# A change to a kernel

A Trainium2 kernel in raw Bass. Each change is traced through the code before it is run; then its result is given, and at the end why.

## The inputs

From the reference program:

~~~python
kernel_name = 'mk_prb_d2_jaxref_r4_c920f0'
~~~

The reference program's inputs, by name, type and shape:

~~~text
L0_attn_x: float32 [8, 512, 256]
L0_attn_W_in: float32 [1024, 256]
L0_attn_conv_w: float32 [512, 1, 4]
L0_attn_conv_b: float32 [512]
L0_attn_W_xproj: float32 [48, 512]
L0_attn_W_dt: float32 [512, 16]
L0_attn_b_dt: float32 [512]
L0_attn_A_log: float32 [512, 16]
L0_attn_D_param: float32 [512]
L0_attn_W_out: float32 [256, 512]
L0_ffn_w_gate: float32 [704, 256]
L0_ffn_w_up: float32 [704, 256]
L0_ffn_w_down: float32 [256, 704]
L1_attn_w_qkv: float32 [768, 256]
L1_attn_b_qkv: float32 [768]
L1_attn_w_out: float32 [256, 256]
L1_attn_b_out: float32 [256]
L1_ffn_wqkv: float32 [2, 256, 1536]
L1_ffn_q_scale: float32 [2, 64]
L1_ffn_k_scale: float32 [2, 64]
L1_ffn_wo: float32 [2, 512, 256]
L1_ffn_ln_g: float32 [2, 256]
L1_ffn_ln_b: float32 [2, 256]
L1_ffn_w1: float32 [2, 256, 1364]
L1_ffn_b1: float32 [2, 1364]
L1_ffn_w2: float32 [2, 682, 256]
L1_ffn_b2: float32 [2, 256]
~~~

## The kernel

This version passes the check below. Parts that the changes do not touch are left out, as marked.

~~~python
from contextlib import ExitStack
import numpy as np
import concourse.bass as bass
from concourse import mybir
ALU = mybir.AluOpType
ACT = mybir.ActivationFunctionType
F32 = mybir.dt.float32
BF16 = mybir.dt.bfloat16
U32 = mybir.dt.uint32
AX = mybir.AxisListType
P = 128
EXPONENT = 0x7F800000
# ... lines 13 to 17 left out
    def at(self, it, k):
        assert 0 <= k <= self.per, (k, self.per)
        return it * self.per + k + 1
def seed(eng, sems, ahead=()):
# ... lines 22 to 25 left out
        self.sem, self.s, self.eng, self.it, self.k = sem, sem.s, eng, 0, 0
    def turn(self, it):
        self.it, self.k = it, 0
    def at(self, k):
        return self.sem.at(self.it, k)
# ... lines 31 to 80 left out
def mamba_and_fp4_ffn(nc, io, W, x1_dram, bc_dram, NB):
    T, D, DI, NS, R, I = 512, 256, 512, 16, 16, 704
    TT, DC, IC = T // P, D // P, DI // P
# ... lines 84 to 115 left out
    with ExitStack() as ctx:
# ... lines 117 to 162 left out
        ps_t = ctx.enter_context(nc.psum_tensor("ps_t", [P, 512], F32))
# ... lines 164 to 168 left out
        s_w = ctx.enter_context(nc.semaphore("a_weights"))
# ... lines 170 to 172 left out
        DOWN_BANKS = [dA[:, 1, 0, :], dA[:, 1, 1, :], dA[:, 0, 1, :]]
        X_BANKS = [ps_p[:, 0, :], ps_p[:, 1, :], dA[:, 0, 0, :], dA[:, 0, 1, :]]
        DT_BANKS = [ps_t[:, :], ps_y[:, :], dA[:, 0, 0, :]]
        Z_BANKS = [ps_p[:, 1, :], ps_p[:, 1, :], ps_y[:, :], ps_t[:, :]]
# ... lines 177 to 185 left out
        x_in = S("a_x_in", 16, "sp")
# ... lines 187 to 189 left out
        g_steps = S("a_g_steps", 2, "pool")
        x_lifted = S("a_x_lifted", 1, "act")
        h_lifted = S("a_h_lifted", TT, "act")
        xn_ready = S("a_xn", TT, "dve")
# ... lines 194 to 308 left out
            def body(b, prev, more, more2):
                for s in range(-2, SCANS):
                    r = s + 2 + ROWS
                    if r < SCANS:
                        sp.wait_ge(dBu_ready.s, dBu_ready.at(b, s + 3))
                        spread_b(b, r)
                    elif r < SCANS + ROWS and more:
                        sp.wait_ge(dBu_ready.s, dBu_ready.at(b, s + 3))
                        if r == SCANS:
                            sp.wait_ge(bc_out.s, bc_out.at(b + 1, 16))
                        spread_b(b + 1, r - SCANS)
                    r = s + ROWS
                    if 0 <= s and r < SCANS:
                        sp.wait_ge(weighed.s, weighed.at(b, s + 1))
                        spread_c(b, r)
                    elif 0 <= s and more:
                        sp.wait_ge(weighed.s, weighed.at(b, s + 1))
                        spread_c(b + 1, r - SCANS)
                    if s == STORE and prev:
                        tail(b - 1)
                    if s == STORE + 2:
                        sp.wait_ge(stored.s, stored.at(b, 0))
                        sp.dma_start(xr[:, :, :], io["x"][b].rearrange("(t p) d -> p t d", p=P)).then_inc(xr_in.s, 16)
                    if s == TAKE_XD + 1 and more:
                        put_bc(b + 1)
                if more2:
                    load_x(b + 2)
# ... lines 336 to 415 left out
            def body(b, prev, more):
                for s in range(SCANS + 3):
                    if s < SCANS:
                        c, g = unit(s)
                        if g == 0:
                            pool.wait_ge(du_ready.s, du_ready.at(b, c + 1))
                        if s == 0 and not prev:
                            pool.wait_ge(w_turned, 11)
                        pool.wait_ge(b_in[s % ROWS].s, b_in[s % ROWS].at(b, landed(s)))
                        if s >= LEAD:
                            pool.wait_ge(weighed.s, weighed.at(b, s - LEAD + 1))
                        elif prev:
                            pool.wait_ge(weighed.s, weighed.at(b - 1, SCANS + s - LEAD + 1))
                        if s >= RING:
                            pool.wait_ge(summed.s, summed.at(b, s - RING + 1))
                        elif prev:
                            pool.wait_ge(summed.s, summed.at(b - 1, SCANS + s - RING + 1))
                        pool.tensor_tensor(hb[:, s % RING, :, :], bcB[:, s % ROWS, :, :],
                                           bc(du[:, c % 2, :].unsqueeze(1), [P, NG, T]), ALU.mult)\
                            .then_inc(dBu_ready.s, 1)
                    if not prev and s < 2:
                        add_delta(b, s + 1)
                    own(b, s, prev, more)
                    if more:
                        prepare(b + 1, s)
# ... lines 441 to 537 left out
            def body(b, prev, more):
                flat = lambda ap: ap.rearrange("p n t -> p (n t)")
                for s in range(SCANS):
                    c, g = unit(s)
                    dve.wait_ge(dA_ready.s, dA_ready.at(b, s + 1))
                    dve.wait_ge(dBu_ready.s, dBu_ready.at(b, s + 1))
                    tile, h_all = hb[:, s % RING, :, :], dA[:, s % 2, :, :]
                    dve.tensor_tensor_scan(flat(h_all), flat(h_all), flat(tile), 0.0, ALU.mult, ALU.add)\
                        .then_inc(scanned.s, 1)
                    if g == 0 and c:
                        gate_y(b, c - 1)
                    if s == 0 and prev:
                        gate_y(b - 1, IC - 1)
                    ffn(b, s, prev, more)
                    if more:
                        prepare(b + 1, s)
                    dve.wait_ge(scanned.s, scanned.at(b, s + 1))
                    dve.wait_ge(c_in[s % ROWS].s, c_in[s % ROWS].at(b, landed(s)))
                    dve.tensor_tensor(tile, h_all, bcC[:, s % ROWS, :, :], ALU.mult).then_inc(weighed.s, 1)
            batches(dve, first, body, tail)
        @block.scalar
        def _(act):
# ... lines 560 to 563 left out
            def take_rows(turned, g):
                act.wait_ge(w_turned, g + 1)
                k, half = divmod(g % 4, 2)
                act.activation(turned[:, k, half * HALF:(half + 1) * HALF], W_BANKS[g % 4][:, 0:HALF], ACT.Copy)\
                    .then_inc(w_copied, 1)
            def take_down(g):
                act.wait_ge(w_turned, 8 + g + 1)
                bank = DOWN_BANKS[g]
# ... lines 572 to 590 left out
            def take_z(b, c):
# ... lines 592 to 597 left out
                bank = Z_BANKS[c] if isinstance(b, int) and b == 0 else ps_t[:, :]
# ... lines 599 to 604 left out
            def prepare(n, s):
# ... lines 606 to 616 left out
                for k in range(DC):
                    if s == TAKE_XN:
                        act.wait_ge(xn_turned.s, xn_turned.at(n, k + 1))
                        act.activation(xnT[:, k, :], ps_p[:, k, :], ACT.Copy).then_inc(xnT_ready.s, 1)
                    if s == TAKE_XQ:
                        act.wait_ge(xq_turned.s, xq_turned.at(n, k + 1))
                        act.activation(xqT[:, k, :], ps_p[:, k, :], ACT.Copy).then_inc(xqT_ready.s, 1)
# ... lines 624 to 635 left out
                for c in range(IC):
                    if s == TAKE_XIN[c]:
# ... lines 638 to 640 left out
                        act.activation(xin[:, c, 3:], ps_p[:, c % 2, :], ACT.Copy).then_inc(xin_ready.s, 1)
# ... lines 642 to 644 left out
                if s == TAKE_XD:
# ... lines 646 to 648 left out
                    act.activation(xd[0:R + 2 * NS, :], ps_p[0:R + 2 * NS, 0, :], ACT.Copy).then_inc(xd_ready.s, 1)
                for c in (2, 3):
                    if s == MOVE_U[c - 2]:
# ... lines 652 to 655 left out
                        act.activation(u[:, c, :], u23[:, c - 2, :], ACT.Copy).then_inc(u_moved.s, 1)
            def take_h(t, half, bank):
                to = slice(t * P, (t + 1) * P)
                if half == 0:
                    act.activation(hqT[:, 0:4, to], bank.rearrange("p (k n) -> p k n", k=4), ACT.Copy)\
                        .then_inc(hqT_ready.s, 1)
                else:
                    act.activation(hqT[:, 4, to], bank[:, 0:P], ACT.Copy)
                    act.activation(hqT[0:64, 5, to], bank[0:64, P:2 * P], ACT.Copy).then_inc(hqT_ready.s, 1)
            def take_last_h(b):
                for half in range(2):
                    act.wait_ge(h_turned.s, h_turned.at(b, 2 * TT - 1 + half))
                    take_h(TT - 1, half, ps_p[:, half, :])
            def take_x1(b, i):
                act.wait_ge(x1_sum.s, x1_sum.at(b, i + 1))
                act.activation(xr[:, 2 * i:2 * i + 2, :], ps_o, ACT.Copy).then_inc(x1_ready.s, 1)
            def take_half(b, s, half, more):
                for t in range(TT):
                    if s == (TAKE_H if more else TAKE_L)[t][half] and (t < TT - 1 or not more):
                        act.wait_ge(h_turned.s, h_turned.at(b, 2 * t + 1 + half))
                        take_h(t, half, ps_t[:, :])
# ... lines 677 to 685 left out
            def ffn(b, s, more):
                take_half(b, s, 0, more)
                if s == (TAKE_SUM if more else TAKE_SUM_L):
                    act.wait_ge(ffn_sum.s, ffn_sum.at(b, 1))
                    act.activation(xr[:, 0:2, :], ps_o, ACT.Copy).then_inc(ffn_ready.s, 1)
# ... lines 691 to 699 left out
            def first(n):
                prepare(n, TAKE_XN)
                for c in range(IC):
                    act.wait_ge(xin_proj.s, xin_proj.at(n, c + 1))
                    act.activation(xin[:, c, 3:], X_BANKS[c], ACT.Copy).then_inc(xin_ready.s, 1)
# ... lines 705 to 716 left out
                act.activation(xd[0:R + 2 * NS, :], ps_p[0:R + 2 * NS, 0, :], ACT.Copy).then_inc(xd_ready.s, 1)
# ... lines 718 to 731 left out
            def tail(b):
                act.wait_ge(x1_sum.s, x1_sum.at(b, 1))
                act.activation(xr[:, 2:4, :], ps_p[:, :, 0:D], ACT.Copy).then_inc(x1_ready.s, 1)
                act.wait_ge(x1_sum.s, x1_sum.at(b, 2))
                act.activation(xr[:, 0, :], ps_t[:, 0:D], ACT.Copy)
                act.activation(xr[:, 1, :], dA[:, 0, 0, 0:D], ACT.Copy).then_inc(x1_ready.s, 1)
            def body(b, prev, more):
                for s in range(SCANS + 1):
                    if s < SCANS:
# ... lines 741 to 747 left out
                        act.activation(dA[:, s % 2, :, 0], nought[:, :], ACT.Copy)
# ... lines 749 to 773 left out
        def _(pe):
# ... lines 775 to 777 left out
            def turn_rows(rows, g):
                k, half = divmod(g % 4, 2)
                if g >= 4:
                    pe.wait_ge(w_copied, g - 3)
                for i in range(4):
                    t = 4 * half + i
# ... lines 784 to 803 left out
            def prepare(n, s, prev):
                warm = not isinstance(n, int) or n > 0
                if s == TURN_XN:
                    pe.wait_ge(xn_ready.s, xn_ready.at(n, TT))
# ... lines 808 to 910 left out
            def turn_h(t, half, bank):
                for k in range(4 * half, (4, KC)[half]):
                    last = pe.transpose(bank[0:kk(k), (k - 4 * half) * P:(k - 4 * half + 1) * P],
                                        h[:, HB[t], k * P:k * P + kk(k)], W["ident"][:, :])
                last.then_inc(h_turned.s, 1)
            def turn_last_h(b):
                pe.wait_ge(hq_ready.s, hq_ready.at(b, TT))
                for half in range(2):
                    turn_h(TT - 1, half, ps_p[:, half, :])
# ... lines 920 to 965 left out
            def first(n):
                pe.wait_ge(xn_ready.s, xn_ready.at(n, TT))
# ... lines 968 to 988 left out
                pe.wait_ge(s_w, 16 * 3)
# ... lines 990 to 1044 left out
def sparse_weights(W):
    D, DC = 256, 2
    w, at = W["gate_up"], 0
# ... lines 1048 to 1054 left out
def load_sparse_weights(eng, io, W):
    D = 256
    w_qkv, w_o, v_bias, o_bias, qk_bias, head_mask = sparse_weights(W)
    for dst, src in ((w_qkv, io["L1_w_qkvT"].rearrange("(c p) n -> p c n", p=P)),
# ... lines 1059 to 1063 left out
        eng.dma_start(dst, src).then_inc(W["b_weights"], 16)
def block_sparse_attention(nc, io, W, x1_dram, xn_dram, base_dram, NB):
    T, D, NH, HD = 512, 256, 16, 16
    TT, DC, G = T // P, D // P, 4
    PARTS = [[(0, 0)], [(0, 1), (0, 2)], [(0, 3), (1, 3)], [(1, 0)], [(1, 1), (1, 2)]]
    QUADS, GROUPS, SLOTS = 5, 10, 3
    with ExitStack() as ctx:
# ... lines 1071 to 1075 left out
        w_qkv, w_o, v_bias, o_bias, qk_bias, head_mask = sparse_weights(W)
# ... lines 1077 to 1091 left out
        xT = sb("b_xT", [P, DC, T])
# ... lines 1093 to 1095 left out
        v_rows = sb("b_v_rows", [P, TT, D])
# ... lines 1097 to 1106 left out
        ps_s = ctx.enter_context(nc.psum_tensor("b_ps_s", [P, 4, 512], F32))
        ps_t = ctx.enter_context(nc.psum_tensor("b_ps_t", [P, 3, 512], F32))
        ps_o = ctx.enter_context(nc.psum_tensor("b_ps_o", [P, 512], F32))
# ... lines 1110 to 1116 stand in the diff
                for k in range(GROUPS):
                    uses += [("p", m, k, z) for z in range(2)]
                    if more and m == 0 and k in (3, 4):
                        uses += [("x", 2 * (k - 3)), ("x", 2 * (k - 3) + 1)]
                    if more and k == 5:
                        uses += [("qk", m, 0), ("qk", m, 1)]
            return {use: at for at, use in enumerate(uses)}
        FIRST = {use: at - len(AHEAD) for at, use in enumerate(AHEAD)}
        USES, LAST = bank_uses(True), bank_uses(False)
        def bank(use):
            return ps_t[:, (use + len(AHEAD)) % 3, :]
        def used(b, use):
            return b * len(USES) + use + len(AHEAD) + 2
        filled = S("b_filled", len(USES), "pe")
        emptied = S("b_emptied", len(USES), "act")
        xn_ready = S("b_xn", TT, "dve")
        xb_ready = S("b_xb", 1, "pool")
        masked = S("b_masked", 2 * DC, "pool")
        v_proj = S("b_v_proj", 1, "pe")
        v_taken = S("b_v_taken", 1, "dve")
# ... lines 1137 to 1140 left out
        qa_ready = S("b_qa_ready", 2 * DC, "dve")
# ... lines 1142 to 1147 left out
        oT_ready = S("b_oT_ready", DC, "dve")
# ... lines 1149 to 1153 left out
        x_in = S("b_x_in", 16, "sp")
        xb_in = S("b_xb_in", 16, "sp")
        v_steps = S("b_v_steps", TT, "dve")
        ticks = S("b_ticks", 1, "dve")
# ... lines 1158 to 1164 stand in the diff
            return slice(32 * g, 32 * g + 32)
        def query_heads(k):
# ... lines 1167 to 1172 left out
            return ap if blk == 0 else ap.rearrange("p (b n) -> p b n", n=P)[:, 0:blk + 1:blk, :]
        def shaped(ap, blk):
# ... lines 1175 to 1184 stand in the diff
            seed(sp, sems["sp"], done_ahead)
            tiles = lambda ap: ap.rearrange("(t p) d -> p t d", p=P)
            def load_x(n):
                sp.wait_ge(xn_ready.s, xn_ready.at(n, 0))
                sp.dma_start(x_sb[:, :, :], tiles(x1_dram[n])).then_inc(x_in.s, 16)
            def put_xn(n):
                sp.wait_ge(xn_ready.s, xn_ready.at(n, TT))
# ... lines 1192 to 1198 left out
            def body(b, prev, n, more):
                if n is not None:
                    put_xn(n)
                    if more:
                        load_x(n + 1)
                if prev is not None:
                    put_rows(prev)
                    load_xb(b)
# ... lines 1207 to 1217 left out
            with sp.Fori(1, NB - 2) as b:
# ... lines 1219 to 1224 left out
        def _(pool):
            seed(pool, sems["pool"], done_ahead)
            clear_local_weights(pool, W)
            by_head = v[:, :, :, :].rearrange("p t (g e) (f d) -> p t g e f d", e=2, f=2)
            pool.memset(sixteenths[:, :], 0.0).then_inc(s_const, 1)
            pool.memset(swap[:, :, :, :], 0.0).then_inc(s_const, 1)
            pool.wait_ge(s_const, 2)
            pool.affine_select(out=sixteenths[:, :], in_=sixteenths[:, :], compare_op=ALU.not_equal, fill=1.0,
                               base=0, pattern=[[-HD, 8]], channel_multiplier=1).then_inc(s_const, 1)
            for f in range(2):
                pool.affine_select(out=swap[:, :, f, :], in_=swap[:, :, f, :], compare_op=ALU.not_equal, fill=1.0,
                                   base=-HD * (1 - f), pattern=[[-2 * HD, G], [-1, HD]], channel_multiplier=1)\
                    .then_inc(s_const, 1)
            pool.memset(negmax[:, :, :, :], 0.0).then_inc(s_const, 1)
# ... lines 1239 to 1241 left out
            last.then_inc(s_const, 1)
            pool.memset(mhalf[:, :], -0.5)
            pool.memset(eps[:, :], LN_EPS).then_inc(s_const, 1)
            pool.wait_ge(s_const, CONSTANTS)
            pool.wait_ge(s_w, 16 * 6)
            pool.wait_ge(s_mask, MASKS)
            def root(n):
                pool.wait_ge(mv_ready.s, mv_ready.at(n, TT))
                pool.tensor_tensor(veps[:, :], mv[:, :, 1], eps[:, :], ALU.add).then_inc(g_steps.s, 1)
                pool.wait_ge(g_steps.s, g_steps.at(n, 1))
                pool.tensor_tensor(rstd[:, :], veps[:, :], mhalf[:, :], ALU.pow).then_inc(rstd_ready.s, 1)
# ... lines 1253 to 1256 left out
            def mask(n, m, e, uses, b):
                pool.wait_ge(emptied.s, used(n if b is None else b, uses["qk", m, 1]))
                if b is not None:
                    pool.wait_ge(filled.s, used(b, uses["p", m, 9 if e else 5, 1]))
                pool.tensor_tensor(qa[:, m, e, :], raw[:, 0, :], bc(pair_mask[:, e:e + 1], [P, T]), ALU.mult)
                pool.tensor_scalar(ka[:, m, e, :], raw[:, 1, :], row_mask[:, e:e + 1], ones_row[:, e:e + 1],
                                   ALU.mult, ALU.add).then_inc(masked.s, 1)
            def add_v_bias(m):
                of = v_rows[:, :, m * P:(m + 1) * P].rearrange("p t (g e d) -> p t g e d", e=2, d=HD)
# ... lines 1266 to 1270 left out
            def place_v(n, m):
                pool.wait_ge(v_taken.s, v_taken.at(n, 1))
                pool.wait_ge(pv_done.s, pv_done.at(n, 0) if m else pv_done.at(n, 0) - QUADS)
                add_v_bias(m)
            def part_out(b, m):
                pool.wait_ge(first_out.s, first_out.at(b, m + 1))
                pool.wait_ge(out_parts.s, out_parts.at(b, m))
# ... lines 1278 to 1293 stand in the diff
                    mask(n, 0, 0, USES, b)
                part_out(b, 0)
                if more:
                    mask(n, 0, 1, USES, b)
                add_bias(b)
# ... lines 1299 to 1304 stand in the diff
            batches(pool, first, body, lambda b: None)
        @block.vector
        def _(dve):
            seed(dve, sems["dve"], done_ahead)
            st = Steps(v_steps, dve)
            dve.wait_ge(s_w, 16 * 6)
            dve.wait_ge(s_const, CONSTANTS)
# ... lines 1312 to 1317 left out
            def statistics(n):
                st.turn(n)
                dve.wait_ge(x_in.s, x_in.at(n, 16))
                for t in range(TT):
                    st.done(dve.bn_stats(stats[:, t, :], x_sb[:, t, :]))
                dve.wait_ge(st.s, st.at(TT))
                dve.memset(tick[:, :], 0.0).then_inc(ticks.s, 1)
                for t in range(TT):
                    dve.bn_aggr(mv[:, t, :], stats[:, t, :]).then_inc(mv_ready.s, 1)
                st.end()
            def norm(n):
                dve.wait_ge(rstd_ready.s, rstd_ready.at(n, 1))
                dve.wait_ge(xn_stored.s, xn_stored.at(n, 0))
                for t in range(TT):
                    dve.tensor_scalar(xn[:, t, :], x_sb[:, t, :], mv[:, t, 0:1], rstd[:, t:t + 1],
                                      ALU.subtract, ALU.mult).then_inc(xn_ready.s, 1)
# ... lines 1334 to 1350 left out
            def add_maxima(n, m):
                dve.wait_ge(max_turned.s, max_turned.at(n, m + 1))
                dve.wait_ge(masked.s, masked.at(n, 2 * m + 2))
                for e in range(2):
                    dve.scalar_tensor_tensor(qa[:, m, e, :], ps_s[:, 0, :], ones_row[:, e:e + 1], qa[:, m, e, :],
                                             ALU.mult, ALU.add).then_inc(qa_ready.s, 1)
            def take_second_out(b, m):
                dve.wait_ge(pv_done.s, pv_done.at(b, m * QUADS + QUADS))
                dve.wait_ge(o_ready.s, o_ready.at(b, m + 1))
                dve.wait_ge(oT_ready.s, oT_ready.at(b, m))
# ... lines 1361 to 1363 left out
            def invert(b, m, part):
                cols = slice(part * P, (part + 1) * P)
                if part == 0:
                    dve.wait_ge(out_parts.s, out_parts.at(b, m + 1))
                    dve.wait_ge(inv_swapped.s, inv_swapped.at(b, m))
                last = dve.reciprocal(inv[:, cols], den[:, cols])
                if part == 3:
                    last.then_inc(inv_ready.s, 1)
            def divide(b, m):
                dve.wait_ge(inv_swapped.s, inv_swapped.at(b, m + 1))
                dve.wait_ge(out_done.s, out_done.at(b, 0))
                dve.tensor_tensor(oT[:, m, :], num[:, :], ps_s[:, 0, :], ALU.mult).then_inc(oT_ready.s, 1)
            def take_v(n):
                dve.wait_ge(v_proj.s, v_proj.at(n, 1))
                dve.wait_ge(v_ready.s, v_ready.at(n, 0))
                dve.tensor_copy(v_rows[:, :, :], ps_s[:, 0:2, :].rearrange("p a (t d) -> p (a t) d", t=2)).then_inc(v_taken.s, 1)
# ... lines 1380 to 1383 left out
                dve.tensor_tensor(res[:, :, :], ps_s[:, 0:2, :].rearrange("p a (t d) -> p (a t) d", t=2), xb[:, :, :], ALU.add)\
                    .then_inc(res_ready.s, 1)
# ... lines 1386 to 1394 stand in the diff
                if k < 8:
                    if m == 0:
                        maximum(b, 1, k + 2, pair_of(1, k + 2))
                    elif more:
# ... lines 1399 to 1417 stand in the diff
                        add_maxima(b, 1)
                    if prev and k == 9:
                        add_rows(b - 1)
                for k in range(GROUPS):
# ... lines 1422 to 1435 stand in the diff
                    invert(b, 1, part)
                divide(b, 1)
                add_rows(b)
            batches(dve, first, body, last)
# ... lines 1440 to 1446 stand in the diff
                act.activation(xT[:, k, half], bank(use)[:, 0:256], ACT.Copy).then_inc(emptied.s, 1)
            def take_qk(n, m, keys, b, use):
                act.wait_ge(filled.s, used(b, use))
# ... lines 1450 to 1455 stand in the diff
                act.activation(pt[:, i % SLOTS, g, :], bank(use), ACT.Exp).then_inc(emptied.s, 1)
            def pt_free(b, m, i, prev):
# ... lines 1458 to 1465 left out
            def take_first_out(b, m):
                act.wait_ge(pv_done.s, pv_done.at(b, m * QUADS + 3))
                act.wait_ge(o_ready.s, o_ready.at(b, m))
                act.activation(o_raw[:, :], ps_o[:, :], ACT.Copy).then_inc(first_out.s, 1)
# ... lines 1470 to 1479 stand in the diff
                        if k % 2 == 0:
                            pt_free(b, m, k // 2, prev)
                        for z in range(2):
                            exponents(b, m, k, z, uses["p", m, k, z])
                        if more and m == 0 and k in (3, 4):
                            for h in (2 * (k - 3), 2 * (k - 3) + 1):
                                take_x(b + 1, h, b, uses["x", h])
                        if more and k == 5:
                            for keys in range(2):
                                take_qk(b + 1, m, keys, b, uses["qk", m, keys])
                        if k == 6:
                            take_first_out(b, m)
            batches(act, first, body, lambda b: None)
# ... lines 1493 to 1500 stand in the diff
                    pe.wait_ge(emptied.s, used(b, use - 3))
            def turn_x(n, h, b, use):
                if h == 0:
                    pe.wait_ge(xn_ready.s, xn_ready.at(n, TT))
                free(b, use)
                k, t0 = h // 2, 2 * (h % 2)
                for t in range(2):
                    last = pe.transpose(bank(use)[:, t * P:(t + 1) * P], xn[:, t0 + t, k * P:(k + 1) * P], ident[:, :])
                last.then_inc(filled.s, 1)
            def project_qk(n, m, keys, b, use, x_use):
                if keys == 0:
                    pe.wait_ge(emptied.s, used(b, x_use))
                free(b, use)
                at = (DC * keys + m) * P
                for k in range(DC):
                    last = pe.matmul(bank(use), w_qkv[:, k, at:at + P], xT[:, k, :], start=(k == 0), stop=(k == DC - 1))
                last.then_inc(filled.s, 1)
            def project_v(n):
                for t in range(TT):
                    for k in range(DC):
# ... lines 1521 to 1526 stand in the diff
                    pe.wait_ge(masked.s, masked.at(n, 2 * m + (1 if k == 0 else 2)))
                parts = PARTS[i][::-1] if i == 2 else PARTS[i]
# ... lines 1529 to 1535 left out
            def score_keys(b, m, k, uses):
                i = k // 2
                if k in (0, 4):
                    pe.wait_ge(qa_ready.s, qa_ready.at(b, 2 * m + (1 if k == 0 else 2)))
                parts = PARTS[i]
                w = T // len(parts)
                for z, g in enumerate(key_heads(k)):
                    use = uses["p", m, k, z]
                    free(b, use)
                    for c, (e, blk) in enumerate(parts):
                        last = pe.matmul(shaped(bank(use)[:, c * w:(c + 1) * w], blk),
                                         ka[rows(g), m, e, blk * P:(blk + 1) * P], attended(qa[rows(g), m, e, :], blk),
                                         start=True, stop=True)
                    last.then_inc(filled.s, 1)
            def turn_maxima(n, m):
                pe.wait_ge(max_ready.s, max_ready.at(n, m * GROUPS + GROUPS))
                for t in range(TT):
                    last = pe.transpose(ps_s[:, 0, t * P:(t + 1) * P], negmax[:, m, t, :], ident[:, :])
                last.then_inc(max_turned.s, 1)
            def weigh(b, m, i, uses, b_used):
                pe.wait_ge(emptied.s, used(b_used, uses["p", m, 2 * i + 1, 1]))
# ... lines 1557 to 1577 left out
            def project_out(b):
                pe.wait_ge(oT_ready.s, oT_ready.at(b, DC))
                for t in range(TT):
                    for k in range(DC):
                        last = pe.matmul(ps_s[:, t // 2, t % 2 * D:t % 2 * D + D], oT[:, k, t * P:(t + 1) * P], w_o[:, k, :],
                                         start=(k == 0), stop=(k == DC - 1))
                last.then_inc(out_done.s, 1)
# ... lines 1585 to 1607 stand in the diff
                    if k < 8:
                        if k == 0:
                            pe.wait_ge(qa_ready.s, qa_ready.at(b, 2))
                            pe.wait_ge(v_taken.s, v_taken.at(b, 1))
# ... lines 1612 to 1614 left out
                    elif more:
                        pe.wait_ge(max_ready.s, max_ready.at(b, 2 * GROUPS) if k == 8 else max_ready.at(n, 1))
                        score(n, 0, k - 8, 1)
# ... lines 1618 to 1623 stand in the diff
                        for h in (2 * (k - 3), 2 * (k - 3) + 1):
                            turn_x(n, h, b, uses["x", h])
                    if more and k == 5:
                        for keys in range(2):
                            project_qk(n, 0, keys, b, uses["qk", 0, keys], uses["x", 3])
# ... lines 1629 to 1638 stand in the diff
                for k in range(GROUPS):
                    if more:
                        if k == 1:
                            if prev:
                                pe.wait_ge(res_ready.s, res_ready.at(b, 0))
                            else:
                                pe.wait_ge(qa_ready.s, qa_ready.at(b, 4))
                        elif k == 6:
                            pe.wait_ge(v_taken.s, v_taken.at(n, 1))
# ... lines 1648 to 1661 left out
                        else:
                            score(n, 1, k - 8, 1)
# ... lines 1664 to 1669 stand in the diff
                        pe.wait_ge(max_ready.s, max_ready.at(n, 6))
                        project_v(n)
                    if more and k == 5:
                        for keys in range(2):
                            project_qk(n, 1, keys, b, uses["qk", 1, keys], uses["x", 3])
# ... lines 1675 to 1683 stand in the diff
                project_out(b)
            batches(pe, first, body, last)
def local_attention_weights(nc, ctx, W):
    D, JC, HID, INNER, HD, L = 256, 6, 682, 512, 64, 2
# ... lines 1688 to 1699 left out
def load_qkv(eng, io, W, l):
    eng.dma_start(W["c_w_qkv"][:, :, :], io["L1_ffn_wqkv"][l].rearrange("(c p) n -> p c n", p=P)).then_inc(W["c_qkv_in"], 16)
def load_first_rows(eng, W, stream):
    eng.dma_start(W["c_x"][:, :, :], stream[0].rearrange("(t p) d -> p t d", p=P)).then_inc(W["c_qkv_in"], 16)
def load_rest(eng, io, W, l):
# ... lines 1705 to 1709 left out
    eng.dma_start(W["c_w_o"][:, :, :], io["L1_ffn_wo"][l].rearrange("(c p) n -> p c n", p=P)).then_inc(W["c_rest_in"], 16)
    for dst, src in ((w_1[:, :, 0:FULL], rows_1(0, FULL)),
# ... lines 1712 to 1714 left out
        eng.dma_start(dst, src).then_inc(W["c_rest_in"], 16)
    for dst, src in ((w_2[:, 0:JC - 1, :], io["L1_ffn_w2"][l, 0:(JC - 1) * P, :].rearrange("(c p) n -> p c n", p=P)),
                     (w_2[0:TAIL, JC - 1, :], io["L1_ffn_w2"][l, (JC - 1) * P:, :])):
        eng.dma_start(dst, src).then_inc(W["c_rest_in"], 16)
def load_tables(eng, io, W):
    for dst, src in ((W["c_rot_c0"][:, :, :, :], io["rot_cos"].rearrange("(t p) a d -> p t a d", p=P)),
                     (W["c_rot_s0"][:, :, :, :], io["rot_sin"].rearrange("(t p) a d -> p t a d", p=P)),
                     (W["c_mask32"][:, :], io["window_mask"])):
        eng.dma_start(dst, src).then_inc(W["c_tables"], 16)
    for l in range(2):
        for dst, src in ((W["c_b1_tail"][64:64 + 42, l, :, :], io["b1_cols"][l][0:42]),
# ... lines 1726 to 1730 left out
            eng.dma_start(dst, src).then_inc(W["c_tables"], 16)
def local_attention_layers(nc, io, W, stream, base_dram, out, NB):
    L, T, D, NH, HD, HID = 2, 512, 256, 8, 64, 682
    TT, DC, IC = T // P, D // P, NH * HD // P
# ... lines 1735 to 1737 left out
    UNITS = len(UNIT)
    PAIRS = UNITS // 2
    HALF = PAIRS // 2
    AHEAD, TURN_LAG, PV_LAG = 3, 2, 3
    with ExitStack() as ctx:
# ... lines 1743 to 1748 left out
        w_qkv, w_o, w_1, w_2 = W["c_w_qkv"], W["c_w_o"], W["c_w_1"], W["c_w_2"]
# ... lines 1750 to 1758 left out
        ticks = sb("c_ticks", [P, UNITS])
        x_sb = W["c_x"]
        xr = sb("c_xr", [P, TT, D])
        xT = sb("c_xT", [P, DC, T + 1])
# ... lines 1763 to 1791 left out
        ps_t = ctx.enter_context(nc.psum_tensor("c_ps_t", [P, 2, 512], F32))
# ... lines 1793 to 1798 left out
        x_in = S("c_x_in", 16, "sp")
# ... lines 1800 to 1803 left out
        v_proj = S("c_v_proj", TT, "pe")
# ... lines 1805 to 1825 left out
        oT_ready = S("c_oT_ready", IC - 1, "act")
# ... lines 1827 to 1830 left out
        v_steps = S("c_v_steps", 2 * TT + 1, "dve")
        mv_ready = S("c_mv", TT, "dve")
        g_steps = S("c_g_steps", 2, "pool")
        rstd_ready = S("c_rstd_ready", 1, "pool")
# ... lines 1835 to 1852 left out
        def layers(eng, first, body):
            first(0)
            for l in range(L):
                if NB > 1:
                    with eng.Fori(0, NB - 1) as b:
# ... lines 1858 to 1869 left out
        def _(sp):
# ... lines 1871 to 1875 left out
            def body(l, b, it, nl, nb):
                if nl is not None and nl != l:
                    sp.wait_ge(v_proj.s, v_proj.at(it, TT))
                    load_qkv(sp, io, W, nl)
                sp.wait_ge(xa_ready.s, xa_ready.at(it, 0))
                sp.dma_start(xr[:, :, :], fours(stream[l, b])).then_inc(xr_in.s, 16)
                if nl is not None:
                    sp.wait_ge(x_turned.s, x_turned.at(it, DC))
                    if nl != l:
                        sp.wait_ge(stored.s, stored.at(it - NB + 1, 16))
                    sp.dma_start(x_sb[:, :, :], tiles(stream[nl, nb])).then_inc(x_in.s, 16)
                if l < L - 1:
                    sp.wait_ge(xo_ready.s, xo_ready.at(it, 2))
                    sp.dma_start(fours(stream[l + 1, b]), xo[:, :, :]).then_inc(stored.s, 16)
                if nl is not None and nl != l:
                    sp.wait_ge(wo_done.s, wo_done.at(it, 1))
                    sp.wait_ge(ag_proj.s, ag_proj.at(it, JC))
                    sp.wait_ge(y_done.s, y_done.at(it, 2))
                    load_rest(sp, io, W, nl)
# ... lines 1895 to 1897 left out
        def _(pool):
# ... lines 1899 to 1901 left out
            pool.memset(xT[:, 1, 0:1], 0.0).then_inc(s_c, 1)
# ... lines 1903 to 1932 left out
            def residual(l, it):
# ... lines 1934 to 1937 left out
                ins.then_inc(g_steps.s, 1)
                pool.wait_ge(g_steps.s, g_steps.at(it, 2))
# ... lines 1940 to 1944 left out
            def root(it):
                pool.wait_ge(mv_ready.s, mv_ready.at(it, TT))
                pool.tensor_tensor(veps[:, :], mv[:, :, 1], eps[:, :], ALU.add).then_inc(g_steps.s, 1)
                pool.wait_ge(g_steps.s, g_steps.at(it, 1))
                pool.tensor_tensor(rstd[:, :], veps[:, :], mhalf[:, 0:TT], ALU.pow).then_inc(rstd_ready.s, 1)
# ... lines 1950 to 1954 left out
            def body(l, b, it, nl, nb):
                n, more = it + 1, nl is not None
                for u in range(UNITS):
                    scale_rows(it, u)
                if more:
                    turn_heads(n, 0)
                    inverse_norms(n, 0)
                    scale_heads(n, 0)
                    turn_heads(n, 1)
                    inverse_norms(n, 1)
                root(it)
                if more:
                    scale_heads(n, 1)
                    turn_heads(n, 2)
                    inverse_norms(n, 2)
                    scale_heads(n, 2)
                residual(l, it)
                if more:
                    turn_heads(n, 3)
                    inverse_norms(n, 3)
                    scale_heads(n, 3)
            layers(pool, first, body)
        @block.vector
        def _(dve):
# ... lines 1979 to 1982 left out
            st = Steps(v_steps, dve)
# ... lines 1984 to 2021 left out
            def masked_maximum(it, u):
                w = P * nk(u)
                dve.wait_ge(scores.s, scores.at(it, u + 1))
                dve.memset(ticks[:, u:u + 1], 0.0)
# ... lines 2026 to 2040 left out
            def first(it):
# ... lines 2042 to 2047 left out
                for u in range(2 * AHEAD):
# ... lines 2049 to 2051 left out
            def body(l, b, it, nl, nb):
                n, more = it + 1, nl is not None
                take_p(it, 0)
                for s in range(AHEAD, PAIRS + TURN_LAG):
# ... lines 2056 to 2076 left out
                for half in (slice(P, D), slice(0, P)):
                    dve.tensor_tensor(xa[:, :, half], ps_x[:, :, half], xr[:, :, half], ALU.add).then_inc(xa_ready.s, 1)
# ... lines 2079 to 2088 left out
                for t in range(TT):
                    dve.bn_aggr(mv[:, t, :], stats[:, t, :]).then_inc(mv_ready.s, 1)
                dve.wait_ge(rstd_ready.s, rstd_ready.at(it, 1))
                for t in range(TT):
                    for half, src in enumerate((xa[:, t, 0:P], xa[:, t - 1, P:D] if t else xsh)):
                        dve.tensor_scalar(hn[:, t, half * P:(half + 1) * P], src, mv[:, t, 0:1], rstd[:, t:t + 1],
# ... lines 2095 to 2114 left out
                for half in range(2):
                    if half and more:
# ... lines 2117 to 2120 left out
                    ts = slice(2 * half, 2 * half + 2)
                    dve.wait_ge(y_done.s, y_done.at(it, half + 1))
# ... lines 2123 to 2126 left out
        def _(act):
# ... lines 2128 to 2130 left out
            def take_x(n):
                for k in range(DC):
                    act.wait_ge(x_turned.s, x_turned.at(n, k + 1))
                    act.activation(xT[:, k, k:k + T], ps_s[:, k, :], ACT.Copy).then_inc(xT_ready.s, 1)
# ... lines 2135 to 2140 left out
            def take_v(n, t):
                act.wait_ge(v_proj.s, v_proj.at(n, t + 1))
                act.activation(v[:, t, :, 0:HD], halves(ps_o[:, t % 2, :]), ACT.Copy).then_inc(v_ready.s, 1)
            def take_o(it, g):
# ... lines 2145 to 2147 left out
                for i in range(2 if g else 1):
                    act.activation(fours(oT[:, 2 * g + i, :]), ps_o[:, i, :].rearrange("q (p t) -> q p t", t=TT), ACT.Copy).then_inc(oT_ready.s, 1)
# ... lines 2150 to 2158 left out
            def take_second_p(it, s):
# ... lines 2160 to 2164 left out
                act.activation(pt[:, u % 8, 0:w], ps_t[:, 1, 0:w], ACT.Copy).then_inc(pt_second.s, 1)
            def take_q(n, t):
                act.wait_ge(q_turned.s, q_turned.at(n, t + 1))
                act.activation(qT[:, :, t * P:(t + 1) * P], ps_t[:, 0, :].rearrange("p (c n) -> p c n", c=IC), ACT.Copy)\
                    .then_inc(qT_ready.s, 1)
            def first(it):
                take_x(it)
                for t in range(TT):
                    square(it, t)
                    take_v(it, t)
# ... lines 2175 to 2233 left out
        def _(pe):
# ... lines 2235 to 2243 left out
            def project_qk(n, t):
                if t >= 2:
                    pe.wait_ge(raw_ready.s, raw_ready.at(n, t - 1))
                for a in range(2):
                    for k in range(DC):
                        last = pe.matmul(ps_s[:, pair(t) + a, :], xT[:, k, t * P:(t + 1) * P],
                                         w_qkv[:, k, a * INNER:(a + 1) * INNER], start=(k == 0), stop=(k == DC - 1))
                last.then_inc(q_proj.s, 1)
            def project_v(n, t):
                if t >= 2:
                    pe.wait_ge(v_ready.s, v_ready.at(n, t - 1))
                for k in range(DC):
                    last = pe.matmul(ps_o[:, t % 2, :], xT[:, k, t * P:(t + 1) * P], w_qkv[:, k, 2 * INNER:3 * INNER],
                                     start=(k == 0), stop=(k == DC - 1))
                last.then_inc(v_proj.s, 1)
# ... lines 2259 to 2446 left out
def _rotary_tables():
    n, d, window = 512, 64, 128
    f = np.float32
    half = np.arange(0, d, 2, dtype=f)
# ... lines 2451 to 2456 left out
    qk = lambda t: np.stack([t * scale * f(8.0), t / scale], axis=1).astype(f)
    i, j = np.arange(P)[:, None], np.arange(P)[None, :]
    mask = np.concatenate([np.where(j >= i, 0.0, -1e30), np.where(j <= i, 0.0, -1e30)], axis=1).astype(f)
# ... lines 2460 to 2473 left out
    NB = io["x"].shape[0]
# ... lines 2475 to 2478 left out
~~~

## The check

Each version is built for the chip and then run in the instruction-level simulator with its race detector on. The run must end, and the outputs must be finite and agree with the reference within bounds. A version can fail by a data race, a semaphore race, a deadlock, NaN or inf, wrong values, a read of memory that it has not written, or a refusal by the build. The simulator fills memory that was never written with NaN and refuses most reads of bytes that still belong to an earlier tile.

## Change 1, to the kernel above

~~~diff
--- before.py
+++ after.py
@@ -1110,7 +1110,7 @@
         s_w = W["b_weights"]
         s_const = ctx.enter_context(nc.semaphore("b_const"))
         s_mask = ctx.enter_context(nc.semaphore("b_mask"))
-        AHEAD = [("x", h) for h in range(4)] + [("qk", m, keys) for m in range(DC) for keys in range(2)]
+        AHEAD = [("x", h) for h in range(4)] + [("qk", 0, 0), ("qk", 0, 1), ("v", 0), ("v", 1), ("qk", 1, 0), ("qk", 1, 1)]
         def bank_uses(more):
             uses = []
             for m in range(DC):
@@ -1158,7 +1158,7 @@
         mv_ready = S("b_mv", TT, "dve")
         g_steps = S("b_g_steps", 1, "pool")
         rstd_ready = S("b_rstd", 1, "pool")
-        done_ahead = (x_in, v_steps, ticks, mv_ready, g_steps, rstd_ready, xn_ready)
+        done_ahead = (x_in, v_steps, ticks, mv_ready, g_steps, rstd_ready, xn_ready, v_proj, v_taken)
         CONSTANTS, MASKS = 8, 3
         block = ctx.enter_context(nc.Block())
         def rows(g):
@@ -1175,10 +1175,11 @@
             return ap if blk == 0 else ap.rearrange("p (b n) -> p b n", n=P)
         def batches(eng, first, body, last):
             first()
-            body(0, False, True)
-            with eng.Fori(1, NB - 1) as b:
-                body(b, True, True)
-            body(NB - 1, True, False)
+            body(0, False, True, True)
+            with eng.Fori(1, NB - 2) as b:
+                body(b, True, True, True)
+            body(NB - 2, True, True, False)
+            body(NB - 1, True, False, False)
             last(NB - 1)
         @block.sync
         def _(sp):
@@ -1278,16 +1279,15 @@
                 pool.tensor_tensor(o_num[:, :], o_raw[:, :], bc(row_mask[:, 0:1], [P, T]), ALU.mult)
                 pool.tensor_scalar(o_den[:, :], o_raw[:, :], row_mask[:, 1:2], None, ALU.mult).then_inc(o_ready.s, 1)
             def first():
-                for m in range(DC):
-                    for e in range(2):
-                        mask(0, m, e, FIRST, None)
-                pool.wait_ge(v_taken.s, v_taken.at(0, 1))
+                root(1)
+                for e in range(2):
+                    mask(0, 0, e, FIRST, None)
+                for e in range(2):
+                    mask(0, 1, e, FIRST, None)
                 for m in range(DC):
                     add_v_bias(m)
-            def body(b, prev, more):
+            def body(b, prev, more, more2):
                 n = b + 1
-                if more:
-                    root(n)
                 if prev:
                     place_v(b, 1)
                 if more:
@@ -1299,6 +1299,8 @@
                 if more:
                     place_v(n, 0)
                     mask(n, 1, 0, USES, b)
+                if more2:
+                    root(n + 1)
                 part_out(b, 1)
                 if more:
                     mask(n, 1, 1, USES, b)
@@ -1386,9 +1388,12 @@
             def first():
                 for k in range(GROUPS):
                     maximum(0, 0, k, k % 2)
+                    if k == 1:
+                        statistics(1)
+                    if k == 4:
+                        norm(1)
                 add_maxima(0, 0)
                 maximum(0, 1, 0, 1)
-                take_v(0)
                 maximum(0, 1, 1, 1)
                 dve.wait_ge(W["a_stored"].s, W["a_stored"].at(NB, 0))
             def half(b, m, k, more):
@@ -1399,19 +1404,15 @@
                         maximum(b + 1, 0, k + 2, pair_of(0, k + 2))
                 elif more:
                     maximum(b + 1, m, k - 8, 1)
-            def body(b, prev, more):
+            def body(b, prev, more, more2):
                 n = b + 1
                 for k in range(GROUPS):
                     half(b, 0, k, more)
-                    if more and k == 0:
-                        statistics(n)
-                    if more and k == 2:
-                        norm(n)
                     if prev:
                         if k == 0:
                             take_second_out(b - 1, 1)
-                        if 3 <= k <= 6:
-                            invert(b - 1, 1, k - 3)
+                        if 2 <= k <= 5:
+                            invert(b - 1, 1, k - 2)
                         if k == 7:
                             divide(b - 1, 1)
                     if k == 8:
@@ -1422,14 +1423,18 @@
                     half(b, 1, k, more)
                     if k == 0:
                         take_second_out(b, 0)
-                    if 3 <= k <= 6:
-                        invert(b, 0, k - 3)
+                    if 1 <= k <= 4:
+                        invert(b, 0, k - 1)
                     if more and k == 4:
                         take_v(n)
                     if k == 7:
                         divide(b, 0)
+                    if more2 and k == 5:
+                        statistics(n + 1)
                     if more and k == 8:
                         add_maxima(n, 0)
+                    if more2 and k == 9:
+                        norm(n + 1)
             def last(b):
                 take_second_out(b, 1)
                 for part in range(4):
@@ -1440,7 +1445,6 @@
         @block.scalar
         def _(act):
             seed(act, sems["act"], done_ahead)
-            act.wait_ge(s_w, 16 * 6)
             def take_x(n, h, b, use):
                 k, half = h // 2, slice(256 * (h % 2), 256 * (h % 2) + 256)
                 act.wait_ge(filled.s, used(b, use))
@@ -1450,6 +1454,11 @@
                 act.wait_ge(masked.s, masked.at(n, 2 * m))
                 act.activation(raw[:, keys, :], bank(use), ACT.Identity, bias=qk_bias[:, DC * keys + m:DC * keys + m + 1],
                                scale=1.0).then_inc(emptied.s, 1)
+            def take_first_v(half):
+                use = FIRST["v", half]
+                act.wait_ge(filled.s, used(0, use))
+                act.activation(v_rows[:, 2 * half:2 * half + 2, :], bank(use).rearrange("p (t d) -> p t d", t=2), ACT.Copy)\
+                    .then_inc(emptied.s, 1)
             def exponents(b, m, k, z, use):
                 i, g = k // 2, key_heads(k)[z]
                 act.wait_ge(filled.s, used(b, use))
@@ -1470,10 +1479,14 @@
             def first():
                 for h in range(4):
                     take_x(0, h, 0, FIRST["x", h])
-                for m in range(DC):
-                    for keys in range(2):
-                        take_qk(0, m, keys, 0, FIRST["qk", m, keys])
-            def body(b, prev, more):
+                act.wait_ge(s_w, 16 * 6)
+                for keys in range(2):
+                    take_qk(0, 0, keys, 0, FIRST["qk", 0, keys])
+                for half in range(2):
+                    take_first_v(half)
+                for keys in range(2):
+                    take_qk(0, 1, keys, 0, FIRST["qk", 1, keys])
+            def body(b, prev, more, more2):
                 uses = USES if more else LAST
                 for m in range(DC):
                     for k in range(GROUPS):
@@ -1493,8 +1506,6 @@
         @block.tensor
         def _(pe):
             seed(pe, sems["pe"], done_ahead)
-            pe.wait_ge(s_w, 16 * 6)
-            pe.wait_ge(s_const, CONSTANTS)
             ident = W["ident"]
             def free(b, use):
                 if use >= 3 - len(AHEAD):
@@ -1521,6 +1532,15 @@
                         last = pe.matmul(ps_s[:, t // 2, t % 2 * D:t % 2 * D + D], xT[:, k, t * P:(t + 1) * P],
                                          w_qkv[:, k, 2 * D:3 * D], start=(k == 0), stop=(k == DC - 1))
                 last.then_inc(v_proj.s, 1)
+            def project_first_v(half):
+                use = FIRST["v", half]
+                free(0, use)
+                for t in range(2):
+                    at = (2 * half + t) * P
+                    for k in range(DC):
+                        last = pe.matmul(bank(use)[:, t * D:t * D + D], xT[:, k, at:at + P], w_qkv[:, k, 2 * D:3 * D],
+                                         start=(k == 0), stop=(k == DC - 1))
+                last.then_inc(filled.s, 1)
             def score(n, m, k, pair):
                 i = k // 2
                 if k in (0, 4):
@@ -1585,23 +1605,24 @@
             def first():
                 for h in range(4):
                     turn_x(0, h, 0, FIRST["x", h])
+                pe.wait_ge(s_w, 16 * 6)
+                pe.wait_ge(s_const, CONSTANTS)
                 for keys in range(2):
                     project_qk(0, 0, keys, 0, FIRST["qk", 0, keys], FIRST["x", 3])
                 for k in range(GROUPS):
                     if k >= 2:
                         pe.wait_ge(max_ready.s, max_ready.at(0, k - 1))
                     score(0, 0, k, k % 2)
-                    if k == 4:
-                        for keys in range(2):
-                            project_qk(0, 1, keys, 0, FIRST["qk", 1, keys], FIRST["x", 3])
+                    if k in (1, 3):
+                        project_first_v(k // 2)
+                    if k in (4, 6):
+                        project_qk(0, 1, k // 2 - 2, 0, FIRST["qk", 1, k // 2 - 2], FIRST["x", 3])
                 pe.wait_ge(max_ready.s, max_ready.at(0, GROUPS - 1))
                 turn_maxima(0, 0)
                 score(0, 1, 0, 1)
-                pe.wait_ge(qa_ready.s, qa_ready.at(0, 2))
-                project_v(0)
                 pe.wait_ge(max_ready.s, max_ready.at(0, GROUPS + 1))
                 score(0, 1, 1, 1)
-            def body(b, prev, more):
+            def body(b, prev, more, more2):
                 n = b + 1
                 uses = USES if more else LAST
                 for k in range(GROUPS):
@@ -1618,6 +1639,10 @@
                     score_keys(b, 0, k, uses)
                     if prev and k == 0:
                         weigh(b - 1, 1, 4, USES, b - 1)
+                    if k == 8:
+                        if prev:
+                            pe.wait_ge(oT_ready.s, oT_ready.at(b, 0))
+                        turn_maxima(b, 1)
                     if k in (2, 4, 6, 8):
                         weigh(b, 0, (k - 2) // 2, uses, b)
                     if more and k in (3, 4):
@@ -1629,10 +1654,6 @@
                     if prev and k == 7:
                         pe.wait_ge(max_ready.s, max_ready.at(b, 2 * GROUPS - 1))
                         swap_inverse(b - 1, 1)
-                    if k == 8:
-                        if prev:
-                            pe.wait_ge(oT_ready.s, oT_ready.at(b, 0))
-                        turn_maxima(b, 1)
                     if prev and k == 9:
                         pe.wait_ge(qa_ready.s, qa_ready.at(b, 4))
                         project_out(b - 1)
@@ -1664,6 +1685,9 @@
                     score_keys(b, 1, k, uses)
                     if k == 0:
                         weigh(b, 0, 4, uses, b)
+                    if more and k == 8:
+                        pe.wait_ge(oT_ready.s, oT_ready.at(b, 1))
+                        turn_maxima(n, 0)
                     if k in (2, 4, 6, 8):
                         weigh(b, 1, (k - 2) // 2, uses, b)
                     if more and k == 4:
@@ -1675,9 +1699,6 @@
                     if k == 7:
                         pe.wait_ge(*((max_ready.s, max_ready.at(n, 9)) if more else (res_ready.s, res_ready.at(b, 0))))
                         swap_inverse(b, 0)
-                    if more and k == 8:
-                        pe.wait_ge(oT_ready.s, oT_ready.at(b, 1))
-                        turn_maxima(n, 0)
             def last(b):
                 weigh(b, 1, 4, LAST, b)
                 swap_inverse(b, 1)
~~~

### Trace

1. Hunks in order.
- AHEAD grows from 8 to 10 uses, with ("v",0) and ("v",1) between the two qk pairs. This touches bank numbering of `ps_t` and the `filled`/`emptied` counts.
- `done_ahead` gains `v_proj` and `v_taken`.
- `batches` peels trip NB-2 and passes `more2`.
- Pool `first` opens with `root(1)`, then masks of m=0, then of m=1, then `add_v_bias`. The `v_taken` wait is gone. In `body`, `root(n)` becomes `root(n + 1)` before `part_out(b, 1)`.
- DVE `first` gains `statistics(1)` and `norm(1)` and drops `take_v(0)`. `body` does `statistics(n + 1)` and `norm(n + 1)` in its second half, and the `invert` slots shift.
- ACT: `s_w` wait moves after `take_x`; new `take_first_v` writes `v_rows`.
- PE: `s_w` and `s_const` waits move after `turn_x`; new `project_first_v`; projections of qk m=1 split over k 4 and 6; `turn_maxima` moves ahead of `weigh`.

2. Counts. USES has 20 "p" for each m, 4 "x" and 2 "qk" for each m: 20+20+4+4 = 48. FIRST runs x -10..-7, qk0 -6,-5, v -4,-3, qk1 -2,-1. `used(0, -10)` = -10+10+2 = 2, the value after one increment on a seed of 1. `used(0, -1)` = 11, the tenth increment. Banks: use -10 is bank 0 and use 0 is 10%3 = 1. `free` waits on `use - 3` from use -7, so bank reuse is ordered by `emptied`. Orders agree: PE fills x, qk0, v0 (k 1), v1 (k 3), qk10 (k 4), qk11 (k 6); ACT takes them in that order. The numbering holds.

3. Is `v_rows` written before Pool adds its bias? ACT writes it in `take_first_v` (uses -4, -3). Pool's `mask(0, 1, e, FIRST, None)` waits `emptied` for use -1, value 11, which needs all ten ACT increments. That wait replaces the removed `v_taken` wait.

4. `v_proj` and `v_taken` as done ahead: batch 0 makes no increment of either now, and the other members of the tuple are likewise absent for batch 0. `take_v(1)` waits `v_proj.at(1, 1)` = 3. If the seed places them at `at(1, 0)` = 2, `project_v(1)` brings 3. The body of `seed` is left out, but the numbering is consistent with how `mv_ready` was used: `at(1, TT)` = 4+4+1 = 9, reached from 5 by four `bn_aggr` increments.

5. New operands: `project_first_v` writes two 256-column fp32 outputs in one bank, 512 columns in all, and each two-step group ends before the next starts. The ACT Copy reads PSUM and writes SBUF. Both are legal.

6. Pool `first`, run by hand. Its first call is `root(1)`: `pool.wait_ge(mv_ready.s, mv_ready.at(n, TT))` with n=1, so value 9. Who supplies it? Only `statistics(1)` on DVE, whose `bn_aggr(...)` lines do `.then_inc(mv_ready.s, 1)`. In DVE `first` it stands after `maximum(0, 0, k, k % 2)` for k=0 and k=1.

7. What do those maxima need? The body of `maximum` is left out, but it reduces the scores that PE puts in `ps_s`, pair by pair. PE waits `max_ready.at(0, k - 1)` before re-using a pair. PE must therefore finish `score(0, 0, 0, 0)` and `score(0, 0, 1, 1)` first.

8. PE reaches `score(0, 0, 0, 0)` after `turn_x` and `project_qk`. For k in (0, 4) it does `pe.wait_ge(masked.s, masked.at(n, 2 * m + (1 if k == 0 else 2)))`, here `masked.at(0, 1)` = 2. `masked` is not in `done_ahead`, so its seed is 1. The increment comes from Pool's `mask(0, 0, 0, FIRST, None)`.

9. That mask stands behind `root(1)` in Pool's program. The circle closes: Pool waits `mv_ready` 9; DVE cannot reach `statistics(1)` before the scores; PE cannot score before `masked` 2; Pool gives `masked` only after `root(1)`. Could the seed of `mv_ready` already be 9? Then the old `body(0)`, with `root(1)` beside `statistics(1)`, would have been unordered, and `done_ahead` covers batch 0 only. Could another engine increment it? It is declared for "dve", and the printed increments are in `statistics`. The old Pool `first` did all its masks before any `root`, so it had no such cycle.

10. ACT in that state: it takes x and qk0, after which `take_first_v(0)` waits for `filled` of use -4, which PE issues only after k=1. ACT stops too and frees nobody.

11. Remaining places. `norm(1)` overwrites `xn`. PE's `turn_x(0)` reads precede the scores that the preceding maximum needs, and matmuls complete in program order by the Trainium skill's TensorE page. In `body`, `norm(n + 1)` follows `add_maxima(n, 0)`, hence PE's `turn_maxima(n, 0)`, which is after `turn_x(n)`. SP's `load_x(n + 1)` in body b follows `put_xn(n)`, and `xn` for n is finished one trip earlier now, so `statistics(n + 1)` gets its data. Pool's later `root(n + 1)` waits for statistics placed at k=5 of DVE's second half. It comes after `mask(n, 1, 0)`, so DVE's k=8 `add_maxima(n, 0)`, whose own `masked` wait needs only the masks of m=0, can proceed.

12. Does `statistics(1)` before the `a_stored` wait touch memory still being stored? The allocations are left out, and DVE never gets that far.

13. Weighing: the cycle of steps 6 to 9 holds on every schedule and is met in the prologue, before any possible race in DVE's moved writes. The forecast is a hang with Pool at `mv_ready`, PE at `masked`, and DVE in its first maximum.

Verdict before the run: it deadlocks (chance of passing: 3 in 100).

### Result

The version deadlocked.

~~~text
DeadlockException: Deadlock detected!
simulate(): machine quiescent with 66 timeline(s) still parked — deadlock:
  core 0 I-5025: parked on SemWait { wait: SyncWait { sync_type: semaphore, id: 178, ant_name: Some("b_xn"), wait_mode: sem_ge_imm, wait_value: Some(9), wait_reg: None }, receive_overhead_ns: 0 }
  core 0 I-5123: parked on SemWait { wait: SyncWait { sync_type: semaphore, id: 202, ant_name: Some("b_mv"), wait_mode: sem_ge_imm, wait_value: Some(9), wait_reg: None }, receive_overhead_ns: 35 }
  core 0 I-5336: parked on SemWait { wait: SyncWait { sync_type: semaphore, id: 184, ant_name: Some("b_scores"), wait_mode: sem_ge_imm, wait_value: Some(2), wait_reg: None }, receive_overhead_ns: 7 }
[cut]
~~~

## Trying a fix

Step 9 found it: Pool parks in `root(1)` on `b_mv` 9, while `b_scores` 2 is what `maximum` likely awaits. The cut message hides PE's `masked` wait. `root(1)` must follow both m=0 masks, the second because `norm(1)` follows the k=4 maximum.

~~~diff
--- before.py
+++ after.py
@@ -1280,7 +1280,7 @@
                 pool.tensor_scalar(o_den[:, :], o_raw[:, :], row_mask[:, 1:2], None, ALU.mult).then_inc(o_ready.s, 1)
             def first():
-                root(1)
                 for e in range(2):
                     mask(0, 0, e, FIRST, None)
+                root(1)
                 for e in range(2):
                     mask(0, 1, e, FIRST, None)
~~~

Both m=0 masks now precede `root(1)`, so the scores up to k=4 can run, `statistics(1)` supplies the nine, and `norm(1)` gets `rstd_ready`. No count changes. The m=1 masks follow and need the projection after k=6, which waits for the k=4 maximum. What remains open is a race that the hang hid: `statistics(1)` and `norm(1)` now stand before the `a_stored` wait, and allocations are left out. A pass is likelier than not. Chance of passing: 75 in 100.

The patched version passed the check.

The run confirms that the hang is gone and showed no hidden race; the patched version was not run on a chip. The patch cures the fault and keeps the hoist, giving up only `root(1)` as Pool's first call. "`root(1)` must follow both m=0 masks" is false: the k = 0 and k = 1 maxima need only the first mask, and Pool could give the second after `root(1)`, before `norm(1)`. Tying `b_scores` to `maximum` guessed at left-out lines.

## Why change 1 failed

The rule comes from the code: each engine runs its queue in program order, and a wait must be met by an increment that does not itself stand behind that wait.

Before the change, Pool's `first` held all four masks and no `root`; `root(n)` opened `body`, so PE had its `masked` counts before Pool waited for any statistics.

A chip would hang too: the Trainium skill's page on debugging hangs names an unsatisfiable set of semaphore waits as a cause. Not run on a chip.

The trace in hindsight. The forecast was right, and by the real cause. Steps 6 to 9 decided it, and they hold. Recounting `masked.at(0, 1)` = 2, the 48 uses, `used(0, -10)` = 2, `used(0, -1)` = 11 and `v_proj.at(1, 1)` = 3 agrees with the code.

Steps 4, 7, 8 and 9 leaned on the unprinted bodies of `seed` and `maximum`; the `b_mv` wait still parked at 9 settles that `mv_ready` was not seeded that high. Step 12, on the allocations, stayed open; the patched version keeps that order and showed no race in the simulator.

To carry over. When work for the next batch is hoisted into a prologue, check for each new wait that its producer on the other engine does not need, through any chain, something queued after that wait on the waiting engine.
